# A change to a kernel

A Trainium2 kernel in raw Bass. Each change is traced through the code before it is run; then its result is given, and at the end why.

## The inputs

From the reference program:

~~~python
kernel_name = 'mk_gnn_ffn_d1_gnn_r16_0338d9'
~~~

The reference program's inputs, by name, type and shape:

~~~text
x: float32 [625, 768]
src: int32 [20000]
dst: int32 [20000]
L0_gnn_W1: float32 [768, 1024]
L0_gnn_a_src1: float32 [4, 256]
L0_gnn_a_dst1: float32 [4, 256]
L0_gnn_b1: float32 [1024]
L0_gnn_g1: float32 [1024]
L0_gnn_be1: float32 [1024]
L0_gnn_Wr1: float32 [768, 1024]
L0_gnn_br1: float32 [1024]
L0_gnn_W2: float32 [1024, 768]
L0_gnn_a_src2: float32 [1, 768]
L0_gnn_a_dst2: float32 [1, 768]
L0_gnn_b2: float32 [768]
L0_gnn_g2: float32 [768]
L0_gnn_be2: float32 [768]
L0_gnn_Wr2: float32 [1024, 768]
L0_gnn_br2: float32 [768]
L0_ffn_ln1_g: float32 [768]
L0_ffn_ln1_b: float32 [768]
L0_ffn_ln2_g: float32 [768]
L0_ffn_ln2_b: float32 [768]
L0_ffn_Wq: float32 [12, 768, 64]
L0_ffn_Wk: float32 [12, 768, 64]
L0_ffn_Wv: float32 [12, 768, 64]
L0_ffn_Wp: float32 [768, 768]
L0_ffn_bp: float32 [768]
L0_ffn_Wg: float32 [768, 8]
L0_ffn_W1: float32 [8, 768, 3072]
L0_ffn_b1: float32 [8, 3072]
L0_ffn_W2: float32 [8, 3072, 768]
L0_ffn_b2: float32 [8, 768]
~~~

## The kernel

This version passes the check below. Parts that the changes do not touch are left out, as marked.

~~~python
from contextlib import ExitStack
import concourse.bass as bass
from concourse import mybir
F32, F16, I32, U32 = mybir.dt.float32, mybir.dt.float16, mybir.dt.int32, mybir.dt.uint32
ACT = mybir.ActivationFunctionType
ALU = mybir.AluOpType
AX_X = mybir.AxisListType.X
BIG = 1e30
BANK = 512
SLOT = 2 * BANK
SLOTS = 4
def item_plan(T, HEADS, FH, FC):
    plan = [(("edges",), "D"), (("bounds",), "D")]
# ... lines 14 to 16 left out
    for layer, heads in ((1, HEADS), (2, 1)):
        if layer == 2:
            for t in range(T + 1):
                if t < T:
                    plan.append((("h1T", t), "D"))
                if t >= 1:
                    plan.append((("xl2", t - 1), "A"))
        n = heads * T
        for i in range(n + 2):
            if i == 0:
                plan.append((("src_row", layer, 0), "A"))
            elif i % T == T - 2 and i // T + 1 < heads:
                plan.append((("src_row", layer, i // T + 1), "A"))
            if 1 <= i <= n:
                plan.append((("probT", layer, i - 1), "A"))
            if i >= 2:
                plan.append((("agg", layer, i - 2), "D"))
        plan += [((f"res{layer}", t), "D") for t in range(T)]
    for t in range(T + 1):
        if t < T:
            plan.append((("hT", t), "A"))
        if t >= 1:
            plan.append((("V", t - 1), "D"))
    plan += [(("QT", c), "D") for c in range(FC)] + [(("KT", c), "D") for c in range(FC)]
    n = T * FH
    for i in range(n + 3):
        if i < n:
            plan.append((("score", i), "D"))
        if 2 <= i < n + 2:
# ... lines 46 to 52 stand in the diff
            plan.append((("proj", t), "D"))
        if 2 <= t < T + 2:
            plan.append((("h2T", t - 2), "A"))
        if t >= 3:
            plan.append((("gate", t - 3), "A"))
    plan += [(("rank",), "D"), (("selT",), "D")]
    plan += [(("b2sum", t), "D") for t in range(T)]
    return plan
def gnn_moe_kernel(nc, x, src, dst, g_W1, g_as1, g_ad1, g_b1, g_g1, g_be1, g_Wr1, g_br1, g_W2, g_as2, g_ad2,
                   g_b2, g_g2, g_be2, g_Wr2, g_br2, ln1_g, ln1_b, ln2_g, ln2_b, Wq, Wk, Wv, Wp, bp, Wg,
                   W1, b1, W2, b2, out):
    N, D = x.shape
    NE = src.shape[0]
    P = 125
    T = N // P
    HEADS, HID = g_as1.shape
    HC = HEADS * HID
    FH, _, HS = Wq.shape
    E, _, DF = W1.shape
    KD, KH = D // 128, HC // 128
    FC = FH * HS // 128
    G, J = 40, NE // (40 * P)
    assert T * P == N and G * J * P == NE and FC * 128 == FH * HS and HS == 64
# ... lines 76 to 84 left out
    plan = item_plan(T, HEADS, FH, FC)
    item = {name: n for n, (name, _) in enumerate(plan)}
# ... lines 87 to 91 left out
    with ExitStack() as ctx:
        def sem(name):
            return ctx.enter_context(nc.semaphore(name))
        SW = 6144
        area = ctx.enter_context(nc.sbuf_tensor("area", [128, 6 * SW], F32))
        TW, XW, CWD = KH * (N + 1), T * D, T * N
        low = ctx.enter_context(nc.sbuf_tensor("low", [128, TW + 2 * XW + CWD], F32))
        psum = ctx.enter_context(nc.psum_tensor("psum", [128, SLOTS * SLOT], F32))
        def A(slot, at, n, parts=128):
            return area[0:parts, slot * SW + at:slot * SW + at + n]
        def v3(ap, a):
            return ap.rearrange("p (a b) -> p a b", a=a)
        T_ = low[:, 0:TW]
        X_ = low[0:P, TW:TW + XW]
        S_ = low[0:P, TW + XW:TW + 2 * XW]
        C_ = low[0:P, TW + 2 * XW:TW + 2 * XW + CWD]
        aT6 = v3(T_[:, 0:KD * N], KD)
        h1T = [v3(T_[:, q * KH * (N + 1) // 2:(q + 1) * KH * (N + 1) // 2].bitcast(F16), KH) for q in range(2)]
        tok = v3(X_, T)
# ... lines 111 to 113 left out
        zbuf = [low[0:P, TW + i * N:TW + (i + 1) * N] for i in range(4)]
        w1_g, wr1_g = v3(A(0, 0, KD * HC), KD), v3(A(1, 0, KD * HC), KD)
        def parts(slot, n):
            return [A(slot, q * n // 2, n // 2).bitcast(F16) for q in range(2)]
        SCALE_UP = 64.0
        staged = A(5, 0, KH * D)
        w2_parts, wr2_parts = parts(0, KH * D), parts(1, KH * D)
        row_a = [A(2, 0, HC, P), A(2, HC, HC, P)]
        AHEAD_G = 4
        oh_src = A(5, 0, AHEAD_G * J * NP // 2, P).bitcast(F16)
        oh_dst = A(5, AHEAD_G * J * NP // 2, AHEAD_G * J * 64, P).bitcast(F16)
        iota16 = A(2, 3556, 313, P).bitcast(F16)
        zero16 = A(2, 3869, BANK // 2).bitcast(F16)
# ... lines 127 to 129 left out
        agg2 = v3(A(2, 0, T * D, P), T)
        row1 = {n: A(3, i * HC, HC, P) for i, n in enumerate(("br1", "b1", "g1", "be1"))}
        row2 = {n: A(3, i * D, D, P) for i, n in enumerate(("br2", "b2", "g2", "be2"))}
        probT = [v3(A(3, 4096 + i * N, N, P), T) for i in range(2)]
        eT = A(3, 4096 + 2 * N, 2 * J * 2 * G, P).rearrange("p (a j g) -> p a j g", a=2, j=J)
        distance = A(2, 4125, NP // 2, P).bitcast(F16)
        xl1, xl2 = v3(A(4, 0, T * HC, P), T), v3(A(4, 0, T * D, P), T)
# ... lines 137 to 143 stand in the diff
        assert len(q_places) == 2 * FH and 19 * QW <= SW and 2 * KW + N + D + P + QW <= SW
        QT = [[v3(q_places[2 * h + part].bitcast(F16), T) for part in range(2)] for h in range(FH)]
        KT = [v3(A(3, part * KW, KW).bitcast(F16), FC) for part in range(2)]
        Vt = [v3(A(2, part * T * D // 2, T * D // 2, P).bitcast(F16), T) for part in range(2)]
        O = v3(A(0, 0, T * D, P), T)
        causal = A(3, 2 * KW, N, P)
        bp_row = A(3, 2 * KW + N, D, P)
# ... lines 151 to 153 left out
        abuf = [low[0:P, TW + 2 * XW + i * N:TW + 2 * XW + (i + 1) * N] for i in range(ROWS)]
        attT = [[v3(A(4, at + part * T * 64, T * 64, P).bitcast(F16), T) for part in range(2)]
                for at in (0, T * 128)]
        n2 = v3(A(5, 0, T * D, P), T)
        h2T = v3(A(4, 0, KD * N), KD)
# ... lines 159 to 161 left out
        w1_s = [[v3(A(c, q * W1W, W1W).bitcast(F16), KD) for q in range(2)] for c in range(C)]
        w2_s = [[v3(A(c, 2 * W1W + q * W2W, W2W).bitcast(F16), CK) for q in range(2)] for c in range(C)]
# ... lines 164 to 167 left out
        xt = T_[:, 0:D]
# ... lines 169 to 230 left out
        before = A(3, 2 * KW + N + D, PP // 2, P).bitcast(F16)[:, 0:P]
        ones16 = scratch(P, PP // 2).bitcast(F16)[:, 0:P]
        sel16 = v3(scratch(P, T * E // 2).bitcast(F16), T)
        selT = A(2, 0, T * 64).bitcast(F16)
        b2_parts = [A(2, T * 64 + q * D // 2, D // 2).bitcast(F16) for q in range(2)]
        b1T = T_[:, 4400:4400 + E * DF // 128]
        x_in, edges_in, rows1_in, rows2_in = sem("x_in"), sem("edges_in"), sem("rows1_in"), sem("rows2_in")
        arows1_in, arows2_in, x2_in, small_in = sem("arows1_in"), sem("arows2_in"), sem("x2_in"), sem("small_in")
        w1g_in, wr1g_in, w2g_in, wr2g_in = sem("w1g_in"), sem("wr1g_in"), sem("w2g_in"), sem("wr2g_in")
        wq_in, wk_in, wv_in, wp_in, late_in = sem("wq_in"), sem("wk_in"), sem("wv_in"), sem("wp_in"), sem("late_in")
        consts = sem("consts")
        made = sem("made")
        act_emptied, dve_emptied = sem("act_emptied"), sem("dve_emptied")
        step = sem("step")
        pstep = sem("pstep")
        bounds_v, bounds_r, edge_ready = sem("bounds_v"), sem("bounds_r"), sem("edge_ready")
        oh_ready = [sem(f"oh_ready{d}") for d in range(T)]
        src_act_ready = [sem(f"src_act_ready{d}") for d in range(T)]
        distance_ok = [sem(f"distance_ok{d}") for d in range(T)]
        act_turn, dve_turn = sem("act_turn"), sem("dve_turn")
        counted, absent_ok = sem("counted"), sem("absent_ok")
        oh_used = [sem(f"oh_used{d}") for d in range(T)]
        var_ok, rstd_ok = sem("var_ok"), sem("rstd_ok")
        ln_done = {n: sem(f"ln_{n}") for n in ("x0", "n1", "n2")}
        row_ok, pair_ok, neg_ok, exp_ok, prob_ok = (sem(n) for n in ("row_ok", "pair_ok", "neg_ok", "exp_ok", "prob_ok"))
        epi_a, epi_b, epi_c = sem("epi_a"), sem("epi_b"), sem("epi_c")
        summed = sem("summed")
# ... lines 258 to 264 stand in the diff
        raw_in = [sem(f"raw_in{q}") for q in range(RING)]
        high_ok, dve_low_ok, pool_low_ok = sem("high_ok"), sem("dve_low_ok"), sem("pool_low_ok")
        relu_ok, hthi_ok = sem("relu_ok"), sem("hthi_ok")
        turned_ok = sem("turned_ok")
        xt_in, xt_used, xtT, ht_ok = sem("xt_in"), sem("xt_used"), sem("xtT"), sem("ht_ok")
        hid_mm, hid_cp, hid_tr, hid_relu, hid_used = (sem(n) for n in ("hid_mm", "hid_cp", "hid_tr", "hid_relu", "hid_used"))
        hidhi_ok = sem("hidhi_ok")
        y_cp, y_out = sem("y_cp"), sem("y_out")
        gathered = [sem(f"gathered{t}") for t in range(T)]
        final, stored, sel_ok = sem("final"), sem("stored"), sem("sel_ok")
        all_stored = sem("all_stored")
        def place(name, n=SLOT, parts=128):
            s = item[name] % SLOTS
            return psum[0:parts, s * SLOT:s * SLOT + n]
        def free(pe, name):
            if item[name] >= SLOTS:
                who, n = emptied[item[name] - SLOTS]
                pe.wait_ge(act_emptied if who == "A" else dve_emptied, n)
        def done(eng, name):
            eng.wait_ge(made, item[name] + 1)
        def was_emptied(eng, name):
            who, n = emptied[item[name]]
            eng.wait_ge(act_emptied if who == "A" else dve_emptied, n)
        def tview(name, k, n, parts=128):
            return v3(place(name, k * 128, parts), k)[:, :, 0:n]
# ... lines 290 to 295 left out
        PARTS = ((0, 0), (0, 1), (1, 0))
# ... lines 297 to 338 left out
        def _(sp):
            sp.dma_start(edge_i[:, 0, :], src.rearrange("(g n) -> g n", g=G)).then_inc(edges_in, 16)
            sp.dma_start(edge_i[:, 1, :], dst.rearrange("(g n) -> g n", g=G)).then_inc(edges_in, 16)
            for t in range(T):
                sp.dma_start(tok[:, t, :], x[t * P:(t + 1) * P, :]).then_inc(x_in, 16)
# ... lines 344 to 349 left out
            for i, a in enumerate((ln1_g, ln1_b, ln2_g, ln2_b)):
                sp.dma_start(cols[:, i, :], a.rearrange("(k p) -> p k", p=128),
                             allow_slow_non_contiguous=True).then_inc(small_in, 16)
            sp.dma_start(wg_s[:, :, :], Wg.rearrange("(k p) e -> p k e", p=128)).then_inc(small_in, 16)
            done(sp, ("count", T - 1))
            sp.dma_start(v3(staged, KH), g_W2.rearrange("(k p) n -> p k n", p=128)).then_inc(w2g_in, 16)
            sp.wait_ge(epi_c, T)
            for n, a in (("br2", g_br2), ("b2", g_b2), ("g2", g_g2), ("be2", g_be2)):
                sp.dma_start(row2[n], bcast(a, P)).then_inc(rows2_in, 16)
            for r, a in zip(row_a2, (g_as2, g_ad2)):
# ... lines 360 to 381 stand in the diff
            sp.wait_ge(routed, 1)
            blocks = sp.value_load(nblocks[0:1, 0:1], min_val=1, max_val=NB)
            sp.wait_ge(summed, T)
            with sp.Fori(0, blocks) as b:
                e = sp.value_load(tab[0:1, 0, bass.ds(b, 1)], min_val=0, max_val=E - 1)
                a = sp.value_load(tab[0:1, 1, bass.ds(b, 1)], min_val=0, max_val=E - 1)
                is_first = sp.value_load(tab[0:1, 2, bass.ds(b, 1)], min_val=0, max_val=1)
                with sp.If(is_first > 0):
                    for u, (w, c, q) in enumerate(UNITS):
# ... lines 391 to 405 left out
        def _(pool):
            n = [0]
            def link(ins):
                n[0] += 1
                ins.then_inc(pstep, 1)
                pool.wait_ge(pstep, n[0])
# ... lines 412 to 428 left out
            for rows in (hs_dram, ys_dram):
                for c in range(0, D, 256):
                    pool.dma_start(rows.rearrange("(q p) n -> p q n", p=BR)[:, :, c:c + 256],
                                   zsrc).then_inc(padded, 16)
            norms = [0]
            def inverse_root(t0, t1):
                norms[0] += 1
                pool.wait_ge(var_ok, norms[0])
                link(pool.tensor_scalar(rstd[:, t0:t1], mv[:, t0:t1, 1], EPS, None, ALU.add))
                pool.tensor_tensor(rstd[:, t0:t1], rstd[:, t0:t1], half[:, t0:t1], ALU.pow).then_inc(rstd_ok, 1)
            inverse_root(0, T)
            def split(loaded, n, whole, high_low):
                pool.wait_ge(loaded, n)
                link(pool.tensor_scalar(whole, whole, SCALE_UP, None, ALU.mult))
                link(pool.tensor_copy(high_low[0], whole))
                pool.tensor_tensor(high_low[1], whole, high_low[0], ALU.subtract).then_inc(weights_split, 1)
            done(pool, ("xl1", T - 1))
            split(w2g_in, 16, staged, w2_parts)
            inverse_root(0, T)
            pool.wait_ge(rows1_in, 64)
            for t in range(T):
                pool.wait_ge(epi_a, t + 1)
# ... lines 451 to 474 stand in the diff
                                    base=0, pattern=[[1, P]], channel_multiplier=-1))
            link(pool.memset(zero8, 0.0))
            link(pool.iota(block_no, pattern=[[1, NB]], base=0, channel_multiplier=0, allow_small_or_imprecise_dtypes=True))
# ... lines 478 to 483 stand in the diff
                inverse_root(t, t + 1)
            pool.wait_ge(padded, 32 * (D // 256))
            pool.wait_ge(ln_done["n2"], T)
            pool.wait_ge(routed, 1)
            for t in range(T):
                pool.indirect_dma_start(hs_dram, bass.IndirectOffsetOnAxis(ap=pos_i[:, t:t + 1], axis=0),
                                        n2[:, t, :], None).then_inc(scattered, 16)
# ... lines 491 to 493 left out
            with pool.Fori(0, blocks) as b:
                a = pool.value_load(tab[0:1, 1, bass.ds(b, 1)], min_val=0, max_val=E - 1)
                is_first = pool.value_load(tab[0:1, 2, bass.ds(b, 1)], min_val=0, max_val=1)
                with pool.If(is_first > 0):
                    for u in POOL_UNITS:
                        high_, low_ = unit_parts(u)
                        pool.wait_ge(high_ok, a * U + (u + 1))
                        pool.tensor_tensor(low_, raw_view(u), high_, ALU.subtract).then_inc(pool_low_ok, 1)
# ... lines 502 to 506 left out
        def _(act):
            last = [-1]
            def emptied_by(name, ins):
                assert plan[item[name]][1] == "A" and item[name] > last[0]
                last[0] = item[name]
                ins.then_inc(act_emptied, 1)
            def copy(name, dst, src):
                done(act, name)
                emptied_by(name, act.activation(dst, src, ACT.Copy))
# ... lines 516 to 519 left out
            def no_edge(d):
                act.wait_ge(counted, d + 1)
                act.activation(absent[:, d, :], counts[:, d, :], ACT.Relu, scale=-BIG, bias=big).then_inc(absent_ok, 1)
            for d in range(T):
# ... lines 524 to 529 left out
                with act.Fori(0, groups) as i:
# ... lines 531 to 536 left out
                    act.activation(oh_src[:, bass.ds(i % AHEAD_G * (J * NP) + (J - 1) * NP, N)], distance[:, 0:N],
                                   ACT.Relu, scale=-1.0, bias=ones[0:P, 0:1]).then_inc(src_act_ready[d], 1)
# ... lines 539 to 545 left out
            for layer, heads in ((1, HEADS), (2, 1)):
                if layer == 2:
                    for t in range(T):
                        done(act, ("h1T", t))
                        act.activation(h1T[0][:, :, t * P:(t + 1) * P], tview(("h1T", t), KH, P), ACT.Copy).then_inc(h1_high, 1)
# ... lines 551 to 554 left out
                for i in range(n + 2):
                    g = before_ + i
                    def probT_copy():
                        if i >= 4:
                            done(act, ("agg", layer, i - 4))
                        copy(("probT", layer, i - 2), probT[i % 2], tview(("probT", layer, i - 2), T, P, P))
                    def source_row(h):
                        copy(("src_row", layer, h), src_row[h % 2], place(("src_row", layer, h), N, P))
                    if i < n:
# ... lines 564 to 566 left out
                        if t == 0:
                            was_emptied(act, ("src_row", layer, h))
                        if i >= 4:
                            done(act, ("probT", layer, i - 4))
                        act.activation(zbuf[g % 4], src_row[h % 2], ACT.Identity, scale=-1.0,
                                       bias=a_dst[:, t, h:h + 1]).then_inc(pair_ok, 1)
                    if 1 <= i <= n:
                        act.wait_ge(neg_ok, g)
                        act.activation(zbuf[(g - 1) % 4], zbuf[(g - 1) % 4], ACT.Exp, scale=-1.0,
                                       bias=negm[:, (g - 1) % 4:(g - 1) % 4 + 1]).then_inc(exp_ok, 1)
                    if i >= 2:
                        probT_copy()
                    if i % T == T - 2 and i // T + 1 < heads:
# ... lines 580 to 605 stand in the diff
                    if i >= 4:
                        done(act, ("pv", i - 4))
                    k = (i - 2) // FH + 1
                    done(act, ("attT", i - 2))
                    act.activation(attT[i % 2][0][:, 0:k, 0:P], tview(("attT", i - 2), k, P, P),
                                   ACT.Copy).then_inc(part_high, 1)
                if i < n:
                    was_emptied(act, ("score", i))
                    if i >= 4:
                        was_emptied(act, ("pv", i - 4))
                    w = (i // FH + 1) * P
                    act.activation(abuf[i % ROWS][:, 0:w], abuf[i % ROWS][:, 0:w], ACT.Exp, scale=-1.0,
# ... lines 618 to 625 stand in the diff
            for t in range(T):
                done(act, ("h2T", t))
                for k in range(KD):
                    ins = act.activation(h2T[:, k, t * P:(t + 1) * P], tview(("h2T", t), KD, P)[:, k, :],
                                         ACT.Identity, scale=cols[:, 2, k:k + 1], bias=cols[:, 3, k:k + 1])
                emptied_by(("h2T", t), ins)
                if t >= 1:
                    copy(("gate", t - 1), lg[:, t - 1, :], place(("gate", t - 1), E, P))
            copy(("gate", T - 1), lg[:, T - 1, :], place(("gate", T - 1), E, P))
# ... lines 635 to 637 left out
            def high_part(a, b, u):
# ... lines 639 to 645 left out
                act.activation(unit_parts(u)[0], raw_view(u), ACT.Copy).then_inc(high_ok, 1)
            def tokens_high(b):
                act.wait_ge(turned_ok, b + 1)
                act.wait_ge(hid_mm, b * C + C)
                act.activation(ht[0], turned, ACT.Copy).then_inc(hthi_ok, 1)
            def block_steps(b, e, s_):
                if s_ < C:
                    act.wait_ge(hid_mm, b * C + (C + s_ + 1))
                    act.wait_ge(hid_tr, b * C + (s_ + 1))
                    act.activation(hid[s_ % 2], psum[:, (s_ % 2) * BANK:(s_ % 2 + 1) * BANK],
                                   ACT.Copy).then_inc(hid_cp, 1)
                if s_ == C:
                    tokens_high(b + 1)
                if 1 <= s_ <= C:
# ... lines 660 to 662 left out
                    act.activation(hidT[c % 2][0], v3(relu, CK), ACT.Copy).then_inc(hidhi_ok, 1)
                if s_ == C + 1:
                    act.wait_ge(hid_used, b * C + 2 * C)
                    act.wait_ge(y_out, b * 16 + 16)
                    act.activation(v3(y_o, 2), v3(psum[:, 4 * BANK:6 * BANK], 2)[:, :, 0:D // 2],
                                   ACT.Copy).then_inc(y_cp, 1)
# ... lines 669 to 685 left out
        def _(dve):
            n = [0]
            def link(ins):
                n[0] += 1
                ins.then_inc(step, 1)
                dve.wait_ge(step, n[0])
            last = [-1]
            def emptied_by(name, ins):
                assert plan[item[name]][1] == "D" and item[name] > last[0]
                last[0] = item[name]
                ins.then_inc(dve_emptied, 1)
# ... lines 697 to 722 left out
            dve.tensor_reduce(vm, place(("edges",))[0:2 * T, BANK:BANK + G], AX_X, ALU.max).then_inc(bounds_v, 1)
# ... lines 724 to 736 left out
            for t in range(T):
                normal(tok[:, t, :], tok[:, t, :], t).then_inc(ln_done["x0"], 1)
# ... lines 739 to 752 left out
            for d in range(T):
                lo = dve.value_load(ri[0:1, 2 * d + 1:2 * d + 2], min_val=0, max_val=G - 1)
                groups = dve.value_load(ri[0:1, 2 * d:2 * d + 1], min_val=1, max_val=G)
                columns = iota16[:, P * d:P * d + P]
                columns = bass.AP(tensor=columns.tensor, offset=columns.offset, ap=[columns.ap[0], [0, J], [1, P]])
# ... lines 758 to 771 left out
                dve.tensor_tensor(diag, diag, ident[0:P, 0:P], ALU.add).then_inc(counted, 1)
# ... lines 773 to 780 left out
            def graph_attention(layer, heads, width, agg, bias_row):
# ... lines 782 to 808 left out
                        emptied_by(("agg", layer, i - 3), dve.scalar_tensor_tensor(
                            out=agg[:, t, h * width:(h + 1) * width], in0=place(("agg", layer, i - 3), width, P),
                            scalar=rinv[:, q], in1=bias_row[:, h * width:(h + 1) * width], op0=ALU.mult, op1=ALU.add))
                was_emptied(dve, ("agg", layer, n_ - 1))
# ... lines 813 to 817 left out
            for t in range(T):
                normal(agg1[:, t, :], agg1[:, t, :], t).then_inc(epi_a, 1)
            for t in range(T):
                done(dve, ("res1", t))
                emptied_by(("res1", t), dve.tensor_tensor(res1[:, t, :], place(("res1", t), HC, P), row1["br1"], ALU.add))
                dve.wait_ge(epi_b, t + 1)
                was_emptied(dve, ("res1", t))
                dve.scalar_tensor_tensor(out=res1[:, t, :], in0=agg1[:, t, :], scalar=0.0, in1=res1[:, t, :],
                                         op0=ALU.max, op1=ALU.add).then_inc(epi_c, 1)
            for t in range(T):
                columns = slice(t * P, (t + 1) * P)
                dve.wait_ge(h1_high, t + 1)
                emptied_by(("h1T", t), dve.tensor_tensor(h1T[1][:, :, columns], tview(("h1T", t), KH, P),
                                                         h1T[0][:, :, columns], ALU.subtract))
            dve.wait_ge(arows2_in, 32)
            for t in range(T):
                attention_values(2, t, 1, D, xl2, row_a2)
            dve.wait_ge(rows2_in, 64)
            graph_attention(2, 1, D, agg2, row2["b2"])
# ... lines 837 to 844 stand in the diff
                    op0=ALU.mult, op1=ALU.add))
                dve.wait_ge(epi_b, T + t + 1)
                was_emptied(dve, ("res2", t))
                link(dve.tensor_tensor(total[:, t, :], agg2[:, t, :], total[:, t, :], ALU.add))
                variance(total, D, t, t + 1)
                link(normal(tok[:, t, :], total[:, t, :], t))
                variance(tok, D, t, t + 1)
# ... lines 852 to 872 stand in the diff
                if i < n_:
                    w = (i // FH + 1) * P
                    done(dve, ("score", i))
                    if i >= ROWS:
                        done(dve, ("attT", i - ROWS))
                    emptied_by(("score", i), dve.tensor_tensor_reduce(
                        abuf[i % ROWS][:, 0:w], place(("score", i), w, P), causal[:, N - w:N], -SCALE, 3e38,
                        ALU.add, ALU.min, negm[:, i % 4:i % 4 + 1]))
                if 2 <= i < n_ + 2:
                    if i >= 4:
                        done(dve, ("pv", i - 4))
                    k = (i - 2) // FH + 1
                    hi_, lo_ = attT[i % 2]
                    dve.wait_ge(part_high, 2 * FC + T + i - 1)
                    emptied_by(("attT", i - 2), dve.tensor_tensor(lo_[:, 0:k, 0:P], tview(("attT", i - 2), k, P, P),
                                                                  hi_[:, 0:k, 0:P], ALU.subtract))
                if 2 <= i < n_ + 2:
                    q = slice((i - 2) % 4, (i - 2) % 4 + 1)
                    dve.wait_ge(sc_exp, i - 1)
                    dve.reciprocal(rinv[:, q], rsum[:, q]).then_inc(inverted, 1)
                if i >= 3:
                    t, h = divmod(i - 3, FH)
                    q = slice((i - 3) % 4, (i - 3) % 4 + 1)
                    dve.wait_ge(inverted, (HEADS + 1) * T + i - 2)
                    done(dve, ("pv", i - 3))
# ... lines 898 to 912 stand in the diff
                normal(n2[:, t, :], tok[:, t, :], t).then_inc(ln_done["n2"], 1)
                dve.tensor_tensor(total[:, t, :], total[:, t, :], tok[:, t, :], ALU.add).then_inc(summed, 1)
            was_emptied(dve, ("gate", T - 1))
            def by_token(ap):
                return bass.AP(tensor=ap.tensor, offset=ap.offset, ap=[ap.ap[0], [1, T], [0, E]])
            link(dve.tensor_reduce(tmx, lg, AX_X, ALU.max))
            link(dve.tensor_tensor(sel, lg, by_token(tmx), ALU.is_equal))
            link(dve.tensor_tensor(sel, sel, spread(desc8, (P, T, E), 2), ALU.mult))
# ... lines 921 to 924 left out
            emptied_by(("rank",), dve.tensor_copy(cum, v3(place(("rank",), (T + 1) * E, P), T + 1)))
            was_emptied(dve, ("rank",))
            number = cum[:, T, :]
            link(dve.tensor_scalar(nblk, number, 0.0, None, ALU.is_gt))
            for q in range(1, T):
                link(dve.scalar_tensor_tensor(out=nblk, in0=number, scalar=float(q * BR), in1=nblk,
                                              op0=ALU.is_gt, op1=ALU.add))
            link(dve.tensor_scalar(active, nblk, 0.0, None, ALU.is_gt))
            link(dve.tensor_tensor_scan(nblk_sum, nblk, zero8, 0.0, ALU.add, ALU.add))
            link(dve.tensor_tensor_scan(active_sum, active, zero8, 0.0, ALU.add, ALU.add))
            link(dve.tensor_tensor(start, nblk_sum, nblk, ALU.subtract))
            link(dve.tensor_tensor(order, active_sum, active, ALU.subtract))
            link(dve.tensor_scalar(base8, start, float(BR), None, ALU.mult))
# ... lines 938 to 965 left out
            def low_part(a, b, u):
                if u not in POOL_UNITS:
                    high_, low_ = unit_parts(u)
                    dve.wait_ge(high_ok, a * U + (u + 1))
                    dve.tensor_tensor(low_, raw_view(u), high_, ALU.subtract).then_inc(dve_low_ok, 1)
# ... lines 971 to 976 left out
            def tokens_low(b):
                dve.wait_ge(hthi_ok, b + 1)
                dve.tensor_tensor(ht[1], turned, ht[0], ALU.subtract).then_inc(ht_ok, 1)
# ... lines 980 to 982 left out
            def block_steps(b, e, s_):
                if s_ == 3:
                    turn_in(b + 1)
                if 1 <= s_ <= C:
# ... lines 987 to 998 left out
                    dve.tensor_tensor(hidT[c % 2][1], v3(relu, CK), hidT[c % 2][0],
                                      ALU.subtract).then_inc(hid_relu, 1)
# ... lines 1001 to 1003 left out
            for t in range(T):
                dve.wait_ge(gathered[t], 16)
                dve.tensor_tensor(total[:, t, :], total[:, t, :], back[t], ALU.add).then_inc(final, 1)
        @block.tensor
        def _(pe):
            def turn(name, k, tile):
                free(pe, name)
                w = tile.shape[-1] // k
                parts = tile.shape[0]
# ... lines 1013 to 1016 left out
            def product(name, k, left, right, width, parts):
                free(pe, name)
                at = 0
                while at < width:
                    w = min(BANK, width - at)
                    for q in range(k):
                        ins = pe.matmul(place(name)[0:parts, at:at + w], left(q), right(q)[:, at:at + w],
                                        start=(q == 0), stop=(q == k - 1))
                    at += w
                ins.then_inc(made, 1)
# ... lines 1027 to 1034 left out
            pe.transpose(place(("bounds",))[0:1, 0:2 * T], vm, ident[0:2 * T, 0:2 * T]).then_inc(made, 1)
# ... lines 1036 to 1042 left out
            for d in range(T):
# ... lines 1044 to 1060 left out
                pe.matmul(high, zero16[:, 0:P], zero16[:, 0:N - BANK], start=False, stop=True).then_inc(made, 1)
            def graph_attention(layer, heads, width, xl):
                n_, before_ = heads * T, 0 if layer == 1 else HEADS * T
                for i in range(n_ + 2):
# ... lines 1065 to 1075 left out
                    if i >= 2:
                        h = (i - 2) // T
                        was_emptied(pe, ("probT", layer, i - 2))
                        product(("agg", layer, i - 2), T, lambda k: probT[i % 2][:, k, :],
# ... lines 1080 to 1082 left out
            for t in range(T):
                product(("res1", t), KD, lambda k: aT6[:, k, t * P:(t + 1) * P], lambda k: wr1_g[:, k, :], HC, P)
            pe.wait_ge(weights_split, 1)
            def by_h1(name, t, high_low):
                product((name, t), 3 * KH, lambda k: h1T[PARTS[k % 3][0]][:, k // 3, t * P:(t + 1) * P],
                        lambda k: v3(high_low[PARTS[k % 3][1]], KH)[:, k // 3, :], D, P)
            for t in range(T + 1):
                if t < T:
                    pe.wait_ge(epi_c, t + 1)
                    turn(("h1T", t), KH, res1[:, t, :])
                if t >= 1:
                    was_emptied(pe, ("h1T", t - 1))
                    by_h1("xl2", t - 1, w2_parts)
            graph_attention(2, 1, D, xl2)
# ... lines 1097 to 1116 stand in the diff
            for i in range(n_ + 3):
                if i < n_:
                    t, h = divmod(i, FH)
                    product(("score", i), 3, lambda k: QT[h][PARTS[k][0]][:, t, 0:P],
                            lambda k: KT[PARTS[k][1]][:, h // 2, :], (t + 1) * P, P)
                if 2 <= i < n_ + 2:
                    t = (i - 2) // FH
                    pe.wait_ge(sc_exp, i - 1)
                    turn(("attT", i - 2), t + 1, abuf[(i - 2) % ROWS][:, 0:(t + 1) * P])
                if i >= 3:
                    t, h = divmod(i - 3, FH)
                    if i == 3:
                        was_emptied(pe, ("V", T - 1))
                    was_emptied(pe, ("attT", i - 3))
                    product(("pv", i - 3), 3 * (t + 1), lambda k: attT[(i - 3) % 2][PARTS[k % 3][0]][:, k // 3, 0:P],
                            lambda k: Vt[PARTS[k % 3][1]][:, k // 3, h * HS:(h + 1) * HS], HS, P)
# ... lines 1133 to 1147 stand in the diff
                if t >= 3:
                    was_emptied(pe, ("h2T", t - 3))
                    product(("gate", t - 3), KD, lambda k: h2T[:, k, (t - 3) * P:(t - 2) * P], lambda k: wg_s[:, k, :], E, P)
            pe.wait_ge(sel_ok, 1)
            free(pe, ("rank",))
            for t in range(T + 1):
                for q in range(min(t + 1, T)):
                    ins = pe.matmul(place(("rank",))[0:P, t * E:(t + 1) * E],
# ... lines 1156 to 1160 left out
            for t in range(T):
                ins = pe.transpose(place(("selT",))[0:E, t * 128:t * 128 + P], sel[:, t, :], ident[0:P, 0:P])
            ins.then_inc(made, 1)
            was_emptied(pe, ("selT",))
            for t in range(T):
                product(("b2sum", t), 2, lambda k: selT[:, t * 128:t * 128 + P], lambda k: b2_parts[k], D, P)
            was_emptied(pe, ("b2sum", T - 1))
# ... lines 1168 to 1246 left out
~~~

## The check

Each version is built for the chip and then run in the instruction-level simulator with its race detector on. The run must end, and the outputs must be finite and agree with the reference within bounds. A version can fail by a data race, a semaphore race, a deadlock, NaN or inf, wrong values, a read of memory that it has not written, or a refusal by the build. The simulator fills memory that was never written with NaN and refuses most reads of bytes that still belong to an earlier tile.

## Change 1, to the kernel above

~~~diff
--- before.py
+++ after.py
@@ -46,7 +46,7 @@
             plan.append((("attT", i - 2), "D"))
         if i >= 3:
             plan.append((("pv", i - 3), "D"))
-    plan += [(("OT", t), "AD"[t % 2]) for t in range(T)]
+    plan += [(("OT", t), "D") for t in range(T)]
     plan += [(("b1T",), "A")]
     for t in range(T + 3):
         if t < T:
@@ -137,7 +137,11 @@
         src_row = [A(4, T * HC, N, P), A(3, 4096 + 2 * N, N, P)]
         res1 = v3(A(5, 0, T * HC, P), T)
         row_a2 = [A(2, 4096, D, P), A(2, 4096 + D, D, P)]
-        wq_s, wk_s, wv_s, wp_s = (v3(A(s, 0, KD * D), KD) for s in (0, 1, 4, 1))
+        wv_parts, wq_parts, wk_parts, wp_parts = (parts(s, KD * D) for s in (0, 4, 1, 1))
+        wk_staged = A(3, 0, KD * D)
+        hT_raw = [A(2, T * D + q * KD * P, KD * P) for q in range(2)]
+        wp_staged = [A(4, 2 * T * 128, KD * D // 2), A(0, T * D, KD * D // 2)]
+        hT = OT = [v3(T_[:, q * KD * (N + 1) // 2:(q + 1) * KD * (N + 1) // 2].bitcast(F16), KD) for q in range(2)]
         QW, KW = T * PP // 2, FC * NP // 2
         q_places = ([A(5, i * QW, QW) for i in range(19)] + [A(4, KD * D + i * QW, QW) for i in range(4)] +
                     [A(3, 2 * KW + N + D + P, QW)])
@@ -258,7 +262,8 @@
         b2_high = sem("b2_high")
         zeroed = sem("zeroed")
         weights_split = sem("weights_split")
-        h1_high = sem("h1_high")
+        w_high, w_low = sem("w_high"), sem("w_low")
+        h1_high, hT_high, hT_low, OT_high = sem("h1_high"), sem("hT_high"), sem("hT_low"), sem("OT_high")
         inverted = sem("inverted")
         sc_exp, part_high = sem("sc_exp"), sem("part_high")
         y1_ok, routed, padded, scattered = sem("y1_ok"), sem("routed"), sem("padded"), sem("scattered")
@@ -360,22 +365,23 @@
                 sp.dma_start(r, bcast(a.rearrange("h c -> (h c)"), P)).then_inc(arows2_in, 16)
             done(sp, ("h1T", T - 1))
             sp.dma_start(v3(staged, KH), g_Wr2.rearrange("(k p) n -> p k n", p=128)).then_inc(wr2g_in, 16)
-            done(sp, ("xl2", T - 1))
-            for k in range(KD):
-                sp.dma_start(wq_s[:, k, :].rearrange("p (h s) -> p h s", h=FH),
-                             Wq[:, k * 128:(k + 1) * 128, :].rearrange("h p s -> p h s")).then_inc(wq_in, 16)
+            def load_heads(whole, W, signal):
+                for k in range(KD):
+                    sp.dma_start(v3(whole, KD)[:, k, :].rearrange("p (h s) -> p h s", h=FH),
+                                 W[:, k * 128:(k + 1) * 128, :].rearrange("h p s -> p h s")).then_inc(signal, 16)
+            sp.wait_ge(weights_split, 2)
+            load_heads(staged[:, 0:KD * D], Wv, wv_in)
             done(sp, ("agg", 2, T - 1))
             for t in range(T):
                 sp.dma_start(total[:, t, :], x[t * P:(t + 1) * P, :]).then_inc(x2_in, 16)
-            for k in range(KD):
-                sp.dma_start(wv_s[:, k, :].rearrange("p (h s) -> p h s", h=FH),
-                             Wv[:, k * 128:(k + 1) * 128, :].rearrange("h p s -> p h s")).then_inc(wv_in, 16)
-            done(sp, ("res2", T - 1))
-            for k in range(KD):
-                sp.dma_start(wk_s[:, k, :].rearrange("p (h s) -> p h s", h=FH),
-                             Wk[:, k * 128:(k + 1) * 128, :].rearrange("h p s -> p h s")).then_inc(wk_in, 16)
+            sp.wait_ge(w_low, 1)
+            load_heads(staged[:, 0:KD * D], Wq, wq_in)
+            sp.wait_ge(epi_b, 2 * T)
+            load_heads(wk_staged, Wk, wk_in)
             done(sp, ("KT", FC - 1))
-            sp.dma_start(wp_s, Wp.rearrange("(k p) n -> p k n", p=128)).then_inc(wp_in, 16)
+            for q, half_ in enumerate(wp_staged):
+                sp.dma_start(v3(half_, KD // 2), Wp[q * D // 2:(q + 1) * D // 2, :].rearrange("(k p) n -> p k n", p=128))\
+                    .then_inc(wp_in, 16)
             sp.dma_start(bp_row, bcast(bp, P)).then_inc(late_in, 16)
             sp.dma_start(b2_s, b2).then_inc(late_in, 16)
             sp.dma_start(v3(b1_rows, 2), b1.rearrange("e f -> (e f)").rearrange("(a r c) -> r a c", a=2, c=128)).then_inc(late_in, 16)
@@ -451,24 +457,26 @@
                 link(pool.tensor_tensor(agg1[:, t, :], agg1[:, t, :], row1["g1"], ALU.mult))
                 pool.tensor_tensor(agg1[:, t, :], agg1[:, t, :], row1["be1"], ALU.add).then_inc(epi_b, 1)
             split(wr2g_in, 16, staged, wr2_parts)
+            pool.wait_ge(rows2_in, 64)
+            link(pool.tensor_tensor(row2["be2"], row2["be2"], row2["br2"], ALU.add))
             inverse_root(0, T)
-            pool.wait_ge(rows2_in, 64)
-            for t in range(T):
-                pool.wait_ge(epi_a, T + t + 1)
-                link(pool.tensor_tensor(agg2[:, t, :], agg2[:, t, :], row2["g2"], ALU.mult))
-                link(pool.tensor_tensor(agg2[:, t, :], agg2[:, t, :], row2["be2"], ALU.add))
-                pool.tensor_tensor(agg2[:, t, :], agg2[:, t, :], row2["br2"], ALU.add).then_inc(epi_b, 1)
-            for t in range(T):
-                inverse_root(t, t + 1)
-                inverse_root(t, t + 1)
-            done(pool, ("agg", 2, T - 1))
+            for t in range(T + 1):
+                if t < T:
+                    pool.wait_ge(epi_a, T + t + 1)
+                    link(pool.tensor_tensor(agg2[:, t, :], agg2[:, t, :], row2["g2"], ALU.mult))
+                    pool.tensor_tensor(agg2[:, t, :], agg2[:, t, :], row2["be2"], ALU.add).then_inc(epi_b, 1)
+                if t >= 1:
+                    inverse_root(t - 1, t)
+                    inverse_root(t - 1, t)
+            pool.wait_ge(w_low, 2)
             link(pool.memset(A(5, 0, 19 * QW), 0.0))
             link(pool.memset(A(4, KD * D, 4 * QW), 0.0))
-            was_emptied(pool, ("hT", T - 1))
+            pool.wait_ge(w_low, 3)
             pool.memset(q_places[-1], 0.0).then_inc(zeroed, 1)
             link(pool.memset(causal, 0.0))
             link(pool.affine_select(out=causal[:, N - P:N], in_=causal[:, N - P:N], compare_op=ALU.is_ge, fill=-BIG,
                                     base=0, pattern=[[-1, P]], channel_multiplier=1))
+            pool.wait_ge(hT_low, T)
             link(pool.memset(ones16, 1.0))
             link(pool.memset(before, 1.0))
             link(pool.affine_select(out=before, in_=before, compare_op=ALU.is_gt, fill=0.0,
@@ -478,6 +486,9 @@
             link(pool.iota(iota8, pattern=[[1, E]], base=0, channel_multiplier=0, allow_small_or_imprecise_dtypes=True))
             pool.iota(desc8, pattern=[[-1, E]], base=E, channel_multiplier=0,
                       allow_small_or_imprecise_dtypes=True).then_inc(consts, 1)
+            for q in range(2):
+                rows = slice(q * KD * D // 2, (q + 1) * KD * D // 2)
+                split(wp_in, 32, wp_staged[q], [part[:, rows] for part in wp_parts])
             done(pool, ("OT", 0))
             pool.memset(A(2, 0, T * 64 + D), 0.0).then_inc(zeroed, 1)
             for t in range(T):
@@ -580,26 +591,41 @@
                         source_row(i // T + 1)
             def V_high(t):
                 done(act, ("V", t))
-                act.activation(Vt[0][:, t, :], place(("V", t), D, P), ACT.Copy).then_inc(part_high, 1)
+                act.activation(Vt[0][:, t, :], place(("V", t), D, P), ACT.Copy, scale=1.0 / SCALE_UP).then_inc(part_high, 1)
+            def weights_high(loaded, whole, high_low):
+                act.wait_ge(loaded, 16 * KD)
+                act.activation(high_low[0], whole, ACT.Copy, scale=SCALE_UP).then_inc(w_high, 1)
+            done(act, ("agg", 2, T - 1))
+            weights_high(wv_in, staged[:, 0:KD * D], wv_parts)
+            weights_high(wq_in, staged[:, 0:KD * D], wq_parts)
             act.wait_ge(small_in, 80)
             for t in range(T):
                 done(act, ("hT", t))
+                if t >= 2:
+                    act.wait_ge(hT_low, t - 1)
+                raw_ = v3(hT_raw[t % 2], KD)
                 for k in range(KD):
-                    ins = act.activation(aT6[:, k, t * P:(t + 1) * P], tview(("hT", t), KD, P)[:, k, :],
+                    ins = act.activation(raw_[:, k, :], tview(("hT", t), KD, P)[:, k, :],
                                          ACT.Identity, scale=cols[:, 0, k:k + 1], bias=cols[:, 1, k:k + 1])
                 emptied_by(("hT", t), ins)
+                was_emptied(act, ("hT", t))
+                act.activation(hT[0][:, :, t * P:(t + 1) * P], raw_, ACT.Copy).then_inc(hT_high, 1)
                 if t >= 1:
                     V_high(t - 1)
+                if t == 2:
+                    done(act, ("res2", T - 1))
+                    weights_high(wk_in, wk_staged, wk_parts)
             V_high(T - 1)
             act.wait_ge(zeroed, 1)
             for c in range(FC):
                 done(act, ("QT", c))
                 for q, rows in enumerate(HALVES):
-                    ins = act.activation(QT[2 * c + q][0][rows, :, 0:P], v3(place(("QT", c), N), T)[rows], ACT.Copy)
+                    ins = act.activation(QT[2 * c + q][0][rows, :, 0:P], v3(place(("QT", c), N), T)[rows], ACT.Copy,
+                                         scale=1.0 / SCALE_UP)
                 ins.then_inc(part_high, 1)
             for c in range(FC):
                 done(act, ("KT", c))
-                act.activation(KT[0][:, c, 0:N], place(("KT", c), N), ACT.Copy).then_inc(part_high, 1)
+                act.activation(KT[0][:, c, 0:N], place(("KT", c), N), ACT.Copy, scale=1.0 / SCALE_UP).then_inc(part_high, 1)
             n = T * FH
             for i in range(n + 3):
                 if 2 <= i < n + 2:
@@ -618,8 +644,8 @@
                                    bias=negm[:, i % 4:i % 4 + 1],
                                    accum_out=rsum[:, i % 4:i % 4 + 1]).then_inc(sc_exp, 1)
             for t in range(T):
-                if plan[item["OT", t]][1] == "A":
-                    copy(("OT", t), aT6[:, :, t * P:(t + 1) * P], tview(("OT", t), KD, P))
+                done(act, ("OT", t))
+                act.activation(OT[0][:, :, t * P:(t + 1) * P], tview(("OT", t), KD, P), ACT.Copy).then_inc(OT_high, 1)
             copy(("b1T",), v3(b1T, 2), v3(place(("b1T",), 256), 2)[:, :, 0:96])
             act.wait_ge(zeroed, 2)
             act.activation(b2_parts[0][0:E], b2_s, ACT.Copy).then_inc(b2_high, 1)
@@ -837,8 +863,20 @@
             variance(agg2, D)
             for t in range(T):
                 normal(agg2[:, t, :], agg2[:, t, :], t).then_inc(epi_a, 1)
+            def weights_low(n, whole, high_low):
+                dve.wait_ge(w_high, n)
+                dve.scalar_tensor_tensor(out=high_low[1], in0=whole, scalar=SCALE_UP, in1=high_low[0], op0=ALU.mult,
+                                         op1=ALU.subtract).then_inc(w_low, 1)
+            def hT_lows(t):
+                dve.wait_ge(hT_high, t + 1)
+                columns = slice(t * P, (t + 1) * P)
+                dve.tensor_tensor(hT[1][:, :, columns], v3(hT_raw[t % 2], KD), hT[0][:, :, columns],
+                                  ALU.subtract).then_inc(hT_low, 1)
+            weights_low(1, staged[:, 0:KD * D], wv_parts)
             dve.wait_ge(x2_in, 16 * T)
             for t in range(T):
+                if t == 1:
+                    weights_low(2, staged[:, 0:KD * D], wq_parts)
                 done(dve, ("res2", t))
                 emptied_by(("res2", t), dve.scalar_tensor_tensor(
                     out=total[:, t, :], in0=place(("res2", t), D, P), scalar=1.0 / SCALE_UP, in1=total[:, t, :],
@@ -852,21 +890,32 @@
                 if t >= 4:
                     done(dve, ("hT", t - 4))
                 normal(n1[t % 4], tok[:, t, :], t).then_inc(ln_done["n1"], 1)
-            for t in range(T):
+                if t >= 1:
+                    hT_lows(t - 1)
+            def V_low(t):
                 dve.wait_ge(part_high, t + 1)
-                emptied_by(("V", t), dve.tensor_tensor(Vt[1][:, t, :], place(("V", t), D, P), Vt[0][:, t, :],
-                                                       ALU.subtract))
+                emptied_by(("V", t), dve.scalar_tensor_tensor(
+                    out=Vt[1][:, t, :], in0=place(("V", t), D, P), scalar=1.0 / SCALE_UP, in1=Vt[0][:, t, :],
+                    op0=ALU.mult, op1=ALU.subtract))
+            for t in range(T):
+                V_low(t)
+                if t == 0:
+                    hT_lows(T - 1)
+                if t == 2:
+                    weights_low(3, wk_staged, wk_parts)
             for c in range(FC):
                 dve.wait_ge(part_high, T + c + 1)
                 for q, rows in enumerate(HALVES):
                     hi_, lo_ = QT[2 * c + q]
-                    ins = dve.tensor_tensor(lo_[rows, :, 0:P], v3(place(("QT", c), N), T)[rows], hi_[rows, :, 0:P],
-                                            ALU.subtract)
+                    ins = dve.scalar_tensor_tensor(
+                        out=lo_[rows, :, 0:P], in0=v3(place(("QT", c), N), T)[rows], scalar=1.0 / SCALE_UP,
+                        in1=hi_[rows, :, 0:P], op0=ALU.mult, op1=ALU.subtract)
                 emptied_by(("QT", c), ins)
             for c in range(FC):
                 dve.wait_ge(part_high, T + FC + c + 1)
-                emptied_by(("KT", c), dve.tensor_tensor(KT[1][:, c, 0:N], place(("KT", c), N), KT[0][:, c, 0:N],
-                                                        ALU.subtract))
+                emptied_by(("KT", c), dve.scalar_tensor_tensor(
+                    out=KT[1][:, c, 0:N], in0=place(("KT", c), N), scalar=1.0 / SCALE_UP, in1=KT[0][:, c, 0:N],
+                    op0=ALU.mult, op1=ALU.subtract))
             dve.wait_ge(consts, 2)
             n_ = T * FH
             for i in range(n_ + 3):
@@ -898,15 +947,18 @@
                     emptied_by(("pv", i - 3), dve.tensor_scalar(O[:, t, h * HS:(h + 1) * HS],
                                                                 place(("pv", i - 3), HS, P), rinv[:, q], None, ALU.mult))
             for t in range(T):
-                if plan[item["OT", t]][1] == "D":
-                    done(dve, ("OT", t))
-                    emptied_by(("OT", t), dve.tensor_copy(aT6[:, :, t * P:(t + 1) * P], tview(("OT", t), KD, P)))
+                columns = slice(t * P, (t + 1) * P)
+                dve.wait_ge(OT_high, t + 1)
+                emptied_by(("OT", t), dve.tensor_tensor(OT[1][:, :, columns], tview(("OT", t), KD, P),
+                                                        OT[0][:, :, columns], ALU.subtract))
             dve.wait_ge(b2_high, 1)
             link(dve.tensor_tensor(b2_parts[1][0:E], b2_s, b2_parts[0][0:E], ALU.subtract))
             dve.wait_ge(late_in, 48)
             for t in range(T):
                 done(dve, ("proj", t))
-                emptied_by(("proj", t), dve.tensor_tensor(tok[:, t, :], place(("proj", t), D, P), tok[:, t, :], ALU.add))
+                emptied_by(("proj", t), dve.scalar_tensor_tensor(
+                    out=tok[:, t, :], in0=place(("proj", t), D, P), scalar=1.0 / SCALE_UP, in1=tok[:, t, :],
+                    op0=ALU.mult, op1=ALU.add))
                 was_emptied(dve, ("proj", t))
                 link(dve.tensor_tensor(tok[:, t, :], tok[:, t, :], bp_row, ALU.add))
                 variance(tok, D, t, t + 1)
@@ -1097,20 +1149,25 @@
             pe.wait_ge(weights_split, 2)
             for t in range(T):
                 by_h1("res2", t, wr2_parts)
-            pe.wait_ge(wv_in, 16 * KD)
+            pe.wait_ge(w_low, 1)
             for t in range(T + 1):
                 if t < T:
                     pe.wait_ge(ln_done["n1"], t + 1)
                     turn(("hT", t), KD, n1[t % 4])
                 if t >= 1:
-                    was_emptied(pe, ("hT", t - 1))
-                    product(("V", t - 1), KD, lambda k: aT6[:, k, (t - 1) * P:t * P], lambda k: wv_s[:, k, :], D, P)
-            pe.wait_ge(wq_in, 16 * KD)
+                    pe.wait_ge(hT_low, t)
+                    product(("V", t - 1), 3 * KD, lambda k: hT[PARTS[k % 3][0]][:, k // 3, (t - 1) * P:t * P],
+                            lambda k: v3(wv_parts[PARTS[k % 3][1]], KD)[:, k // 3, :], D, P)
+            def turned_product(name, c, high_low):
+                product((name, c), 3 * KD,
+                        lambda k: v3(high_low[PARTS[k % 3][0]], KD)[:, k // 3, c * 128:(c + 1) * 128],
+                        lambda k: hT[PARTS[k % 3][1]][:, k // 3, 0:N], N, 128)
+            pe.wait_ge(w_low, 2)
             for c in range(FC):
-                product(("QT", c), KD, lambda k: wq_s[:, k, c * 128:(c + 1) * 128], lambda k: aT6[:, k, :], N, 128)
-            pe.wait_ge(wk_in, 16 * KD)
+                turned_product("QT", c, wq_parts)
+            pe.wait_ge(w_low, 3)
             for c in range(FC):
-                product(("KT", c), KD, lambda k: wk_s[:, k, c * 128:(c + 1) * 128], lambda k: aT6[:, k, :], N, 128)
+                turned_product("KT", c, wk_parts)
             was_emptied(pe, ("QT", FC - 1))
             was_emptied(pe, ("KT", FC - 1))
             n_ = T * FH
@@ -1133,15 +1190,15 @@
             was_emptied(pe, ("pv", n_ - 1))
             for t in range(T):
                 turn(("OT", t), KD, O[:, t, :])
-            pe.wait_ge(wp_in, 16)
+            pe.wait_ge(weights_split, 4)
             was_emptied(pe, ("OT", T - 1))
-            was_emptied(pe, ("OT", T - 2))
             pe.wait_ge(late_in, 48)
             turn(("b1T",), 2, b1_rows)
             pe.wait_ge(small_in, 80)
             for t in range(T + 3):
                 if t < T:
-                    product(("proj", t), KD, lambda k: aT6[:, k, t * P:(t + 1) * P], lambda k: wp_s[:, k, :], D, P)
+                    product(("proj", t), 3 * KD, lambda k: OT[PARTS[k % 3][0]][:, k // 3, t * P:(t + 1) * P],
+                            lambda k: v3(wp_parts[PARTS[k % 3][1]], KD)[:, k // 3, :], D, P)
                 if 2 <= t < T + 2:
                     pe.wait_ge(ln_done["n2"], t - 1)
                     turn(("h2T", t - 2), KD, n2[:, t - 2, :])
~~~

### Trace

1. Hunks in order.
- Plan: every `OT` item is emptied by "D".
- Buffers: f16 weight pairs in slots 0 (V), 4 (Q), 1 (K, then P). `wk_staged` is in slot 3, `hT_raw` in slot 2, `wp_staged` in slots 4 and 0. `hT`/`OT` pairs are in `T_`.
- Semaphores: `w_high`, `w_low`, `hT_high`, `hT_low`, `OT_high`.
- SP: Wv then Wq go through `staged`, Wk through `wk_staged`, Wp through two halves.
- Pool: `be2 += br2`; epilogue and `inverse_root` interleaved; new waits before the memsets; two more splits.
- ACT, DVE: weight and activation splits, with 1/64 rescaling.
- PE: three-part products, new waits.

2. Sizes. `iota16` holds 626 f16, so N=625, P=125, T=5 fit, with NP=626 and PP=126. 24 `q_places` give FH=12, FC=6, and D=768, KD=6. Four HC rows up to 4096 fit HC=1024, KH=8. Then QW=315 and KW=1878.

3. Does `T_` hold the new pair? KD*626/2=1878 words each, 3756 of 5008; `b1T` begins at 4400. The old contents are `h1T`, last read by the `res2` products. ACT writes `hT[0]` after `done(act, ("hT", t))`; matmuls complete in program order, so `res2` is over. `OT` reuses the words after every KT product.

4. `staged` (slot 5). Wv arrives after `sp.wait_ge(weights_split, 2)`, whose increment is on the subtract that last reads Wr2. Wq arrives after `w_low` 1, and `w_low` 1 follows `w_high` 1, so both readers are finished. Pool's `memset(A(5, 0, 19 * QW))` follows `w_low` 2. Each load is 6 DMAs, and `16 * KD`=96 is the full count.

5. Slots 0, 4, 1 as f16 destinations, words 0..4608. Slot 0 held `w2_parts` and slot 4 `xl2`; ACT first passes `done(act, ("agg", 2, T - 1))`, after both uses. Slot 1 held `wr2_parts`; `weights_high(wk_in, ...)` follows `done(act, ("res2", T - 1))`. `src_row[0]` at 5120 is outside. The Q places at 4608..5868 adjoin `wq_parts` without overlap.

6. `wk_staged`, slot 3 words 0..4608, covers `row2` (0..3072) and `probT[0]` (4096..4721). SP waits `epi_b` 2T, after Pool's last read of `be2`; the `br2` and `g2` reads are linked earlier. `b2` and `probT` ended with agg. `KT` (0..3756) is written after the KT products, hence after `w_low` 3; `causal` (3756..4381) after Pool's `w_low` 3. `bp_row` at 4381 loads after `done(sp, ("KT", FC - 1))`. The places of `n1` and of `total` are left out; whether either lies here cannot be read.

7. Pool's dropped waits: `done(pool, ("agg", 2, T - 1))` and `was_emptied(pool, ("hT", T - 1))`. The first is implied by `w_low` 2, through `w_high`. The second is implied by `w_low` 3: DVE issues it after `V_low(2)`, behind `hT_lows(4)`, which waits for `hT_high` 5, after ACT's own `was_emptied` of hT 4.

8. `hT_raw`: 3840..4590 and 4590..5340 in slot 2. `agg2` ends at 3840, and `row_a2` (4096..5632) was consumed for layer 2 attention. At t=2 ACT overwrites buffer 0 after `hT_low` 1, when DVE has read trip 0. Within a trip, `was_emptied(act, ("hT", t))` separates the raw write from its read by the Copy. DVE follows `hT_high`. At t=4 the wait is `hT_low` 3, covering trip 2. These close the reuse.

9. `Vt` over `agg2`: `V_high(0)` and `V_high(1)` overwrite agg2[0], 2 and 3 overwrite agg2[1], 4 overwrites part of agg2[2]. V(0) needs `hT_low` 1, issued in DVE trip 1, after trip 0's read of agg2[0]; V(2) needs `hT_low` 3, in trip 3; the low half comes after the loop. Ordered.

10. Can the new waits form a cycle? Items: hT0, hT1, V0, hT2, V1, hT3, V2, hT4, V3, V4, four slots.
- V2 needs V0 emptied by `V_low(0)`, after the DVE loop. DVE trip 4 needs only `hT_high` 4, so hT3, which precedes V2 on PE and needs hT1 emptied. It proceeds.
- ACT at t=2 blocks on `wk_in`, which needs `epi_b` 10. Pool gives that after `inverse_root` for 0..2, all fed by DVE trips 0..2; DVE trip 2 needs `hT_high` 2, given at ACT t=1.
- `V_low(0)` then frees V2 and hT4; `hT_lows(4)` gets `hT_high` 5 before ACT reaches `V_high(3)`. V3 needs V1 emptied by `V_low(1)`, next on DVE. V4 needs hT3 emptied and `hT_low` 5.
- `weights_low(3)` needs `w_high` 3, issued at ACT t=2.
- `weights_low(2)` in DVE trip 1 needs Wq, which needs only `w_low` 1 and the x loads.
No cycle.

11. `var_ok` order: after the agg2 variance, DVE emits two per token, and Pool takes `inverse_root(t - 1, t)` twice per token. DVE needs `epi_b` T+t+1 for its token, given before that pair. Counts match.

12. Wp. The halves are at slot 4 1280..3584, above attT's 1280 words, and slot 0 3840..6144, above O. Both load after KT, when Wq and Wv parts are dead. `split(wp_in, 32, ...)` waits for both DMAs; the destinations are 2304 f16 per half, in dead `wk_parts`. PE's `weights_split` 4 needs all four increments. `h2T` overwrites slot 4 only after proj items start, so after 4. The locations of `b2_s` and `b1_rows`, loaded beside them, are not printed.

13. OT: ACT reads PSUM, `OT_high` orders DVE's read and the emptying, and PE waits for OT 4 emptied. Dropping the T-2 wait is harmless because one engine empties all of them in order. Bank access stays serial.

14. Values. Weights carry 64 through three-term products; V, Q, K and proj each multiply by 1/64 exactly once on the high and low parts. `be2 + br2` merely reassociates a sum. Each DVE instruction has at most one PSUM tensor input; the f16 outputs are in SBUF. Halves share start partitions. The ScalarE page of the Trainium skill gives `func(scale * in + bias)`, so Copy with a scale is the intended product.

15. Weighing: no printed line yields a fault. The riskiest new access is the Wk DMA into slot 3; against the printed users it is closed by `sp.wait_ge(epi_b, 2 * T)`, and the later users by `w_low` 3. The residual risk is unprinted placements such as `n1`, `b2_s` and the scratch area. The forecast is a pass.

Verdict before the run: it passes the check (chance of passing: 73 in 100).

### Result

The version deadlocked.

~~~text
DeadlockException: Deadlock detected!
simulate(): machine quiescent with 25 timeline(s) still parked — deadlock:
  core 0 I-111: parked on SemWait { wait: SyncWait { sync_type: semaphore, id: 118, ant_name: Some("made"), wait_mode: sem_ge_imm, wait_value: Some(114), wait_reg: None }, receive_overhead_ns: 0 }
  core 0 I-1234: parked on SemWait { wait: SyncWait { sync_type: semaphore, id: 118, ant_name: Some("made"), wait_mode: sem_ge_imm, wait_value: Some(96), wait_reg: None }, receive_overhead_ns: 4 }
  core 0 I-3253: parked on SemWait { wait: SyncWait { sync_type: semaphore, id: 170, ant_name: Some("hT_high"), wait_mode: sem_ge_imm, wait_value: Some(3), wait_reg: None }, receive_overhead_ns: 7 }
  core 0 I-513: parked on SemWait { wait: SyncWait { sync_type: semaphore, id: 150, ant_name: Some("var_ok"), wait_mode: sem_ge_imm, wait_value: Some(12), wait_reg: None }, receive_overhead_ns: 35 }
[cut]
~~~

## Trying a fix

The message parks one timeline on `hT_high` 3, one on `made` 96, one on `var_ok` 12; the rest is cut. SP's `made` 114 is `done(sp, ("KT", FC - 1))`, so KT 5 is item 113 and `made` 96 is item 95, hT 2. Its slot belonged to item 91, res2 4, which DVE empties in trip 4. Yet DVE stands in trip 3, in `hT_lows(t - 1)`, waiting for ACT's third `hT_high`. ACT waits for hT 2, PE likely in `free`, and Pool for trip 4's variance: a cycle. The line `hT_lows(t - 1)` under `if t >= 1:` set it off; trace step 10 left out the res2 predecessors. A repair can empty res2 4 before waiting for hT 2. Lagging two trips does this and keeps the order of the low parts.

~~~diff
--- before.py
+++ after.py
@@ -891,6 +891,6 @@
                     done(dve, ("hT", t - 4))
                 normal(n1[t % 4], tok[:, t, :], t).then_inc(ln_done["n1"], 1)
-                if t >= 1:
-                    hT_lows(t - 1)
+                if t >= 2:
+                    hT_lows(t - 2)
             def V_low(t):
                 dve.wait_ge(part_high, t + 1)
@@ -898,4 +898,5 @@
                     out=Vt[1][:, t, :], in0=place(("V", t), D, P), scalar=1.0 / SCALE_UP, in1=Vt[0][:, t, :],
                     op0=ALU.mult, op1=ALU.subtract))
+            hT_lows(T - 2)
             for t in range(T):
                 V_low(t)
~~~

Trip 4 now empties res2 4 before `hT_lows(2)`. `hT_lows(3)` precedes `V_low(0)` and needs hT 3, whose slot hT 1 frees; `hT_lows(4)` keeps its place. ACT's buffer waits stay reachable: `hT_low` 1, 2 and 3 come in trips 2, 3 and 4. V 0 still waits for `hT_low` 1 and V 2 for `hT_low` 3, now in trips 2 and 4, so the `agg2` reuse stays ordered. Five increments remain. The main risk is a race or wrong placement in unprinted lines that the deadlock hid; a pass is more likely. Chance of passing: 84 in 100.

The patched version passed the check.

The pass confirms that the two-trip lag breaks the cycle and that no race or wrong value showed behind it in the simulator; the patched version was not run on a chip. It cures the fault and keeps all of the change. It also moves `hT_lows(0)` and `hT_lows(1)`, which were safe where they stood, back a trip. The two hunks were tested only together.

## Why change 1 failed

The rule is in the kernel's code: `free` makes an item wait until the item `SLOTS`=4 places earlier has been emptied, even where that item belongs to the preceding phase of the plan.

Before change 1 the residual loop held no `hT_lows`, so DVE emptied every res2 without needing hT2.

These are ordinary semaphore waits, so a chip would hang too (not run); the Trainium skill's page on hangs lists unsatisfiable semaphore waits as a cause.

The trace in hindsight. Step 10 failed. It asked about cycles but began its item list at hT0: "Items: hT0, hT1, V0, hT2, ...". The five res2 items just ahead were left off, so the slot predecessors of hT0, hT1, V0 and hT2 (res2 1 to 4) were never written down. It then passed over trip 3 with "DVE trip 4 needs only `hT_high` 4 ... It proceeds", assuming trip 4 is reached.

`plan += [((f"res{layer}", t), "D") for t in range(T)]` stands immediately before the hT/V loop, and `free` uses `emptied[item[name] - SLOTS]`. Reading the two together gives the missing predecessors. In the failing version trips 1 and 2 are safe: hT0 and hT1 need res2 1 and res2 2, emptied earlier in the same trip.

Step 11's matching counts of `var_ok` hold but do not show progress. Step 15's pass rested on step 10.

To carry over. When a wait on another engine's result is put inside a loop that also empties rotating PSUM slots, write each awaited item's slot predecessor, including items of the preceding phase. Where that loop empties the predecessor, check that it does so before the wait; where another engine empties it, check that this does not depend on anything after the wait.
